# A change to a kernel

A Trainium2 kernel in raw Bass. Each change is traced through the code before it is run; then its result is given, and at the end why.

## The inputs

From the reference program:

~~~python
kernel_name = 'mk_prb_d1_jaxref_r2_6c33f7'
_drawn_inputs = setup_inputs
def setup_inputs(seed: int=0):
    np.random.seed(seed)
    _w = jnp.asarray
    def _L0_attn_setup():
        import jax, jax.numpy as jnp
        import numpy as np
        def _parallel_scan_affine(log_a, b):
            T = log_a.shape[1]
            la, bv = (log_a, b)
            stride = 1
            while stride < T:
                la_prev = jnp.roll(la, stride, axis=1).at[:, :stride, :].set(0.0)
                bv_prev = jnp.roll(bv, stride, axis=1).at[:, :stride, :].set(0.0)
                bv = jnp.exp(la) * bv_prev + bv
                la = la + la_prev
                stride *= 2
            return bv
        key = jax.random.key(seed)
        kx, kwz, kwh = jax.random.split(key, 3)
        B, T, D = (4, 2048, 512)
        x = jax.random.normal(kx, (B, T, D), dtype=jnp.float32)
        Wz = jax.random.normal(kwz, (D, D), dtype=jnp.float32) * 0.02
        bz = jnp.zeros((D,), dtype=jnp.float32)
        Wh = jax.random.normal(kwh, (D, D), dtype=jnp.float32) * 0.02
        bh = jnp.zeros((D,), dtype=jnp.float32)
        return {'x': x, 'Wz': Wz, 'bz': bz, 'Wh': Wh, 'bh': bh}
    _L0_attn_in = _L0_attn_setup()
    def _L0_ffn_setup():
        import jax, jax.numpy as jnp
        import numpy as np
        FEATURES = 512
        D_IN = 512
        def fp8_gemm_optimized(x, input_scale, kernel, kernel_scale):
            s_in = input_scale[0]
            s_k = kernel_scale[0]
            x_q = (x.astype(jnp.float32) / s_in).astype(jnp.float8_e4m3fn)
            k_q = (kernel.astype(jnp.float32) / s_k).astype(jnp.float8_e4m3fn)
            y = jnp.dot(x_q.astype(jnp.float32), k_q.astype(jnp.float32), preferred_element_type=jnp.float32)
            return y * (s_in * s_k)
        key = jax.random.key(seed)
        kx, kk, kb = jax.random.split(key, 3)
        x = jax.random.normal(kx, (4, 4096, D_IN), dtype=jnp.float32)
        limit = np.sqrt(6.0 / (D_IN + FEATURES)).astype(np.float32)
        kernel = jax.random.uniform(kk, (D_IN, FEATURES), dtype=jnp.float32, minval=-limit, maxval=limit).astype(jnp.bfloat16)
        input_scale = jnp.ones((1,), dtype=jnp.float32)
        kernel_scale = jnp.ones((1,), dtype=jnp.float32)
        bias = jnp.zeros((FEATURES,), dtype=jnp.bfloat16)
        return {'x': x, 'kernel': kernel, 'input_scale': input_scale, 'kernel_scale': kernel_scale, 'bias': bias}
    _L0_ffn_in = _L0_ffn_setup()
    _d = {'L0_attn_x': _L0_attn_in['x'], 'L0_attn_Wz': _L0_attn_in['Wz'], 'L0_attn_bz': _L0_attn_in['bz'], 'L0_attn_Wh': _L0_attn_in['Wh'], 'L0_attn_bh': _L0_attn_in['bh'], 'L0_ffn_kernel': _L0_ffn_in['kernel'], 'L0_ffn_input_scale': _L0_ffn_in['input_scale'], 'L0_ffn_kernel_scale': _L0_ffn_in['kernel_scale'], 'L0_ffn_bias': _L0_ffn_in['bias']}
    _x0 = _d['L0_attn_x']
    _d['L0_attn_x'] = jax.random.normal(jax.random.fold_in(jax.random.key(seed), 1), (4, 2048, 512), dtype=_x0.dtype)
    del _x0
    return _d
def setup_inputs(seed=0):
    import zlib
    import numpy as np
    out = dict(_drawn_inputs(seed))
    spreads = {'L0_attn_bz': (0.0, 0.8), 'L0_attn_bh': (0.0, 0.1), 'L0_ffn_bias': (0.0, 0.1)}
    factors = {}
    for name, (base, spread) in spreads.items():
        noise = np.random.default_rng([zlib.crc32(name.encode()), seed]).standard_normal(out[name].shape)
        drawn = base * np.exp(spread * noise) if base else spread * noise
        out[name] = jnp.asarray(drawn.astype(out[name].dtype))
    for name, factor in factors.items():
        out[name] = (out[name] * factor).astype(out[name].dtype)
    return out
~~~

## The kernel

This version passes the check below. Parts that the changes do not touch are left out, as marked.

~~~python
from contextlib import ExitStack
import concourse.bass as bass
from concourse import mybir
from concourse.alu_op_type import AluOpType as ALU
ACT = mybir.ActivationFunctionType
AX_X = mybir.AxisListType.X
F32, F16, BF16 = mybir.dt.float32, mybir.dt.float16, mybir.dt.bfloat16
F8, U32, I32 = mybir.dt.float8e4, mybir.dt.uint32, mybir.dt.int32
P = 128
EPS = 1e-5
A_EPS = 1e-8
XN_SCALE = 2.0 ** 10
W_TOP = 2.0 ** 14
W_LEAST = 2.0 ** -40
EXPONENT = 0x7F800000
E4M3_LEAST = 2.0 ** -6
E4M3_ROUND = 1.5 * 2.0 ** 20
E4M3_OVER = 7.33e35
SAFE_S_IN_SQUARED = 2.0 ** -6
def later(value):
    return not isinstance(value, int) or value > 0
def gated_scan_kernel(nc, x_in, wz_in, bz_in, wh_in, bh_in, kern_in, s_in_in, s_k_in, bias_in, out):
    B, SEQ, D = x_in.shape
    E = wz_in.shape[0]
    GT = 512
    TT = GT // P
    KB = D // P
    EB = E // P
    G = B * SEQ // GT
    CHUNKS = SEQ // GT
    XR = B
# ... lines 32 to 37 stand in the diff
        def ps(name, shape, dt):
            return ctx.enter_context(nc.psum_tensor(name, shape, dt))
        def sem(name):
            return ctx.enter_context(nc.semaphore(name))
        x = sb("x_ring", [P, XR, TT, D], F32)
        wnat = sb("w_natural", [P, 2, EB, D], F32)
        kern = sb("kern", [P, KB, E], BF16)
        gate_rows = sb("gate_rows", [2 * EB, P], F32)
        bias_row16 = sb("bias_row16", [EB, P], BF16)
        bias_row = sb("bias_row", [EB, P], F32)
# ... lines 48 to 53 stand in the diff
        s_product = sb("s_product", [P, 1], F32)
        s_scaled = sb("s_scaled", [P, 2], F32)
        s_inverse = sb("s_inverse", [P, 2], F32)
        row_sum = sb("row_sum", [P, 2, EB], F32)
        row_pow = sb("row_pow", [P, 2, EB], F32)
        row_low = sb("row_low", [P, 2, EB], F32)
        row_inv = sb("row_inv", [P, 2, EB], F32)
        unscale = sb("unscale", [P, 2, EB], F32)
        bh_part = sb("bh_part", [P, EB], F32)
        bh_scaled = sb("bh_scaled", [P, EB], F32)
        w_hi = sb("w_hi", [P, 2, KB, E], F16)
        w_lo = sb("w_lo", [P, 2, KB, E], F16)
        kq = sb("kq", [P, EB, KB, P], BF16)
        kv = sb("kv", [P, EB, KB, P], F32)
        km = sb("km", [P, EB, KB, P], F32)
        qv = sb("qv", [P, D], F32)
        qm = sb("qm", [P, D], F32)
        qt = sb("qt", [P, D], F32)
        qr = sb("qr", [P, D], F32)
        stats = sb("stats", [P, 4, 6], F32)
        moments = sb("moments", [P, 4, 2], F32)
# ... lines 75 to 79 left out
        n_hi = sb("n_hi", [P, 2, TT, D], F16)
        n_lo = sb("n_lo", [P, 2, TT, D], F16)
        n_q = sb("n_q", [P, 2, TT, D], BF16)
        n_bf = sb("n_bf", [P, 2, D], BF16)
        n_f8 = sb("n_f8", [P, 2, D], F8)
        x_hi = sb("x_hi", [P, 2, TT, KB, P], F16)
        x_lo = sb("x_lo", [P, 2, TT, KB, P], F16)
        x_q = sb("x_q", [P, 2, TT, KB, P], BF16)
        z = sb("z", [P, 2, GT], F32)
        one_minus_z = sb("one_minus_z", [P, 2, GT], F32)
        a = sb("a", [P, 2, GT], F32)
        b = sb("b", [P, 2, GT], F32)
        h = sb("h", [P, 2, GT], F32)
        h_last = sb("h_last", [P, B, EB], F32)
        y_bf = sb("y_bf", [P, 2, GT], BF16)
        y_biased = sb("y_biased", [P, 2, GT], BF16)
        hy = sb("hy", [P, 2, GT], F32)
        out_sb = sb("out_sb", [P, 2, TT, E], F32)
        pz = ps("pz", [P, TT, P], F32)
        ph = ps("ph", [P, 2, TT, P], F32)
        py = ps("py", [P, TT, P], F32)
        po = ps("po", [P, 2, TT, P], F32)
# ... lines 102 to 114 stand in the diff
        row_sums_ready = sem("row_sums_ready")
        w_scaled = sem("w_scaled")
        w_turned = sem("w_turned")
        w_hi_ready = sem("w_hi_ready")
        w_lo_ready = sem("w_lo_ready")
        bias_row_ready = sem("bias_row_ready")
        cols_turned = sem("cols_turned")
        cols_ready = sem("cols_ready")
        bh_ready = sem("bh_ready")
        kv_ready = sem("kv_ready")
        km_chain = sem("km_chain")
        km_ready = sem("km_ready")
        kq_chain = sem("kq_chain")
        kq_ready = sem("kq_ready")
        x_rounding = sem("x_rounding")
        sp_waited = sem("sp_waited")
        pool_waited = sem("pool_waited")
        dve_waited = sem("dve_waited")
        stats_done = sem("stats_done")
        moments_done = sem("moments_done")
        rstd_chain = sem("rstd_chain")
        shift_ready = sem("shift_ready")
        xn_ready = sem("xn_ready")
        n_bf_ready = sem("n_bf_ready")
        n_lo_ready = sem("n_lo_ready")
        n_bf_used = sem("n_bf_used")
        n_q_ready = sem("n_q_ready")
# ... lines 142 to 147 left out
        b_ready = sem("b_ready")
        h_ready = sem("h_ready")
        h_last_ready = sem("h_last_ready")
        y_ready = sem("y_ready")
        y_biased_ready = sem("y_biased_ready")
        hy_ready = sem("hy_ready")
        turned_back = sem("turned_back")
        out_ready = sem("out_ready")
        def bits(ap):
            return ap.bitcast(U32)
        def flat(ap):
            return ap.rearrange("p t c -> p (t c)")
        HEAD = 2
        ROUNDS = (G - HEAD) // B
        def all_groups(eng, group):
            for g in range(HEAD):
                group(g, g % B, g // B)
            with eng.Fori(0, ROUNDS) as c:
                for j in range(HEAD, HEAD + B):
                    group(c * B + j, j % B, c + j // B)
            for g in range(HEAD + ROUNDS * B, G):
# ... lines 169 to 174 stand in the diff
            return out[r, bass.ds(q * GT, GT), :].rearrange("(t p) d -> p t d", p=P)
        block = ctx.enter_context(nc.Block())
# ... lines 177 to 190 stand in the diff
                if later(g * EB - EB):
                    sp.wait_ge(ph_done, g * EB - EB)
                sp.sem_inc(sp_waited, 1)
                sp.dma_start_transpose(x_hi[:, i].rearrange("p t k c -> p (t k) c"), flat(n_hi[:, i])).then_inc(hi_turned[i], 16)
                sp.dma_start_transpose(x_lo[:, i].rearrange("p t k c -> p (t k) c"), flat(n_lo[:, i])).then_inc(lo_turned[i], 16)
                sp.wait_ge(n_q_ready, g * TT + TT)
                sp.sem_inc(sp_waited, 1)
                if later(g * EB - EB):
                    sp.wait_ge(py_done, g * EB - EB)
                sp.sem_inc(sp_waited, 1)
                sp.dma_start_transpose(x_q[:, i].rearrange("p t k c -> p (t k) c"), flat(n_q[:, i])).then_inc(q_turned[i], 16)
            def store(g, r, q):
# ... lines 203 to 209 stand in the diff
            def group(g, r, q):
                if later(g - 1) and there(g + 2, G):
                    sp.dma_start(x[:, (r + 2) % XR], x_rows((r + 2) % XR, q + (r + 2) // XR)).then_inc(
                        x_loaded[(r + 2) % XR], 16)
                if later(g):
                    if r:
                        store(g - 1, r - 1, q)
                    else:
                        store(g - 1, XR - 1, q - 1)
# ... lines 219 to 227 stand in the diff
            nc.gpsimd.memset(minus_half[:], -0.5).then_inc(consts_ready, 1)
            nc.gpsimd.memset(h_last[:], 0.0).then_inc(consts_ready, 1)
            pool.wait_ge(consts_ready, 3)
            nc.gpsimd.affine_select(out=ident[:], in_=ident[:], compare_op=ALU.not_equal, fill=1.0, base=0,
                                    pattern=[[-1, P]], channel_multiplier=1).then_inc(consts_ready, 1)
            def scale_of_tile(t, i):
                pool.wait_ge(moments_done, t + 1)
                if later(t - 3):
                    pool.wait_ge(xn_ready, t - 3)
                pool.sem_inc(pool_waited, 1)
                nc.gpsimd.tensor_scalar(var_eps[:, i:i + 1], moments[:, i, 1:2], XN_SCALE ** -2, EPS * XN_SCALE ** -2,
                                        ALU.mult, ALU.add).then_inc(rstd_chain, 1)
                pool.wait_ge(rstd_chain, t * 3 + 1)
                nc.gpsimd.tensor_tensor(rstd[:, i:i + 1], var_eps[:, i:i + 1], minus_half[:], ALU.pow).then_inc(rstd_chain, 1)
                pool.wait_ge(rstd_chain, t * 3 + 2)
                nc.gpsimd.tensor_tensor(mean_rstd[:, i:i + 1], moments[:, i, 0:1], rstd[:, i:i + 1],
                                        ALU.mult).then_inc(rstd_chain, 1)
                pool.wait_ge(rstd_chain, t * 3 + 3)
                pool.sem_inc(pool_waited, 1)
                nc.gpsimd.tensor_scalar(shift[:, i:i + 1], mean_rstd[:, i:i + 1], -1.0, 0.0,
                                        ALU.mult, ALU.add).then_inc(shift_ready, 1)
            def round_kernel(eb):
                pool.wait_ge(km_ready, eb + 1)
                nc.gpsimd.tensor_tensor(kv[:, eb], kv[:, eb], km[:, eb], ALU.add).then_inc(kq_chain, 1)
                pool.wait_ge(kq_chain, eb * 3 + 1)
                nc.gpsimd.tensor_tensor(kv[:, eb], kv[:, eb], km[:, eb], ALU.subtract).then_inc(kq_chain, 1)
                pool.wait_ge(kq_chain, eb * 3 + 2)
                nc.gpsimd.tensor_scalar(km[:, eb], kv[:, eb], E4M3_OVER, 0.0, ALU.mult, ALU.mult).then_inc(kq_chain, 1)
                pool.wait_ge(kq_chain, eb * 3 + 3)
# ... lines 257 to 286 stand in the diff
                    act.wait_ge(n_lo_ready, t - 3)
                nc.scalar.activation(xn[:, i], x[:, xslot, i], ACT.Identity, scale=rstd[:, i:i + 1],
                                     bias=shift[:, i:i + 1]).then_inc(xn_ready, 1)
            def high_parts(t, i, slot, turns):
# ... lines 291 to 303 stand in the diff
                    act.wait_ge(w_turned, 2 * eb + w + 1)
                    nc.scalar.activation(w_hi[:, w, :, eb * P:(eb + 1) * P], pw[:, w], ACT.Copy).then_inc(w_hi_ready, 1)
            def scale_kernel(eb):
# ... lines 307 to 335 stand in the diff
                    else:
# ... lines 337 to 357 stand in the diff
                    nc.scalar.activation(y_bf[:, eb % 2], flat(py[:]), ACT.Copy, scale=s_product[:]).then_inc(y_ready, 1)
            all_groups(act, group)
        @block.vector
        def _(dve):
            v = nc.vector
            count = [0]
            def chain(ins):
                count[0] += 1
                ins.then_inc(setup, 1)
                dve.wait_ge(setup, count[0])
            def tile_stats(t, i, xslot):
                v.bn_stats(stats[:, i], x[:, xslot, i]).then_inc(stats_done, 1)
            def tile_moments(t, i):
                dve.wait_ge(stats_done, t + 1)
                if later(t - 3):
                    dve.wait_ge(shift_ready, t - 3)
                dve.sem_inc(dve_waited, 1)
                v.bn_aggr(moments[:, i], stats[:, i]).then_inc(moments_done, 1)
            def scale_w(eb):
                dve.wait_ge(row_sums_ready, 2 * eb + 2)
                chain(v.tensor_scalar(bits(row_pow[:, :, eb]), bits(row_sum[:, :, eb]), EXPONENT, None, ALU.bitwise_and))
                chain(v.tensor_scalar(row_low[:, :, eb], row_pow[:, :, eb], W_LEAST, None, ALU.max))
                chain(v.reciprocal(row_inv[:, :, eb], row_low[:, :, eb]))
                for w in range(2):
                    v.tensor_scalar(wnat[:, w, eb], wnat[:, w, eb], row_inv[:, w, eb:eb + 1], W_TOP,
                                    ALU.mult, ALU.mult).then_inc(w_scaled, 1)
                v.tensor_scalar(unscale[:, :, eb], row_low[:, :, eb], 1.0 / (W_TOP * XN_SCALE), None, ALU.mult)
            def split_w_lo(eb):
                for w in range(2):
                    cut = slice(eb * P, (eb + 1) * P)
                    dve.wait_ge(w_hi_ready, 2 * eb + w + 1)
                    v.tensor_tensor(w_lo[:, w, :, cut], pw[:, w], w_hi[:, w, :, cut], ALU.subtract).then_inc(w_lo_ready, 1)
# ... lines 390 to 392 left out
                v.tensor_scalar(bh_scaled[:, eb:eb + 1], bh_part[:, eb:eb + 1], W_TOP * XN_SCALE, None,
                                ALU.mult).then_inc(bh_ready, 1)
            def kernel_power(eb):
                dve.wait_ge(kv_ready, eb + 1)
                v.tensor_scalar(bits(km[:, eb]), bits(kv[:, eb]), EXPONENT, None, ALU.bitwise_and).then_inc(km_chain, 1)
                dve.wait_ge(km_chain, eb + 1)
                v.tensor_scalar(km[:, eb], km[:, eb], E4M3_LEAST, E4M3_ROUND, ALU.max, ALU.mult).then_inc(km_ready, 1)
            ROUNDING = 6
            def round_e4m3(dst, src, inverse, base):
                v.tensor_scalar(qv[:], src, inverse, None, ALU.mult).then_inc(x_rounding, 1)
                dve.wait_ge(x_rounding, base + 1)
                v.tensor_scalar(bits(qm[:]), bits(qv[:]), EXPONENT, None, ALU.bitwise_and).then_inc(x_rounding, 1)
                dve.wait_ge(x_rounding, base + 2)
                v.tensor_scalar(qt[:], qm[:], E4M3_LEAST, E4M3_ROUND, ALU.max, ALU.mult).then_inc(x_rounding, 1)
                dve.wait_ge(x_rounding, base + 3)
                v.tensor_tensor(qr[:], qv[:], qt[:], ALU.add).then_inc(x_rounding, 1)
                dve.wait_ge(x_rounding, base + 4)
                v.tensor_tensor(qm[:], qr[:], qt[:], ALU.subtract).then_inc(x_rounding, 1)
                dve.wait_ge(x_rounding, base + 5)
                v.tensor_scalar(qv[:], qm[:], E4M3_OVER, 0.0, ALU.mult, ALU.mult).then_inc(x_rounding, 1)
# ... lines 413 to 447 stand in the diff
            v.reciprocal(s_inverse[:], s_scaled[:])
# ... lines 449 to 472 stand in the diff
                    dve.wait_ge(stored[r % 2], (q * 2 + r // 2) * 16)
                cut = slice(eb * P, (eb + 1) * P)
                v.tensor_tensor(out_sb[:, r % 2, :, cut], x[:, r, :, cut], po[:, eb % 2], ALU.add).then_inc(out_ready, 1)
# ... lines 476 to 483 stand in the diff
                    dve.wait_ge(z_ready, s + 1)
                    if not later(g):
# ... lines 486 to 496 stand in the diff
                        elif r:
                            add_x(s - 1, EB - 1, r - 1, q)
                        else:
                            add_x(s - 1, EB - 1, B - 1, q - 1)
                    dve.wait_ge(a_ready, s + 1)
                    dve.wait_ge(b_ready, s + 1)
                    if later(s - 3):
# ... lines 504 to 510 stand in the diff
                                    ALU.add).then_inc(y_biased_ready, 1)
                    dve.wait_ge(h_ready, s + 1)
                    dve.wait_ge(y_biased_ready, s + 1)
                    if later(s - 1):
                        dve.wait_ge(turned_back, s - 1)
# ... lines 516 to 528 stand in the diff
        @block.tensor
        def _(pe):
            def turn_w(eb):
                for w in range(2):
                    pe.wait_ge(w_scaled, 2 * eb + w + 1)
                    if eb:
                        pe.wait_ge(w_lo_ready, 2 * eb + w - 1)
                    for kb in range(KB):
                        last = pe.transpose(pw[:, w, kb], wnat[:, w, eb, kb * P:(kb + 1) * P], ident[:])
                    last.then_inc(w_turned, 1)
            def project(dst, w, eb, slot, turns):
                cut = slice(eb * P, (eb + 1) * P)
                if turns is not None:
                    pe.wait_ge(hi_turned[slot], turns * 16)
                for kb in range(KB):
                    pe.matmul(dst, w_hi[:, w, kb, cut], x_hi[:, slot, :, kb], start=(kb == 0), stop=False)
# ... lines 545 to 550 stand in the diff
            def turn_back(s, eb):
                pe.wait_ge(hy_ready, s + 1)
                if later(s - 1):
                    pe.wait_ge(out_ready, s - 1)
                for t in range(TT):
# ... lines 556 to 567 stand in the diff
                    s = g * EB + eb
                    turns = 2 * q + r // 2 + 1 if eb == 0 else None
# ... lines 570 to 579 stand in the diff
                    if later(s):
                        turn_back(s - 1, (eb - 1) % 4)
                        pe.wait_ge(y_ready, s)
                    else:
                        pe.wait_ge(cols_ready, 1)
                    if not later(g):
                        pe.wait_ge(kq_ready, eb + 1)
                    if eb == 0:
                        pe.wait_ge(q_turned[slot], turns * 16)
                    for kb in range(KB):
                        last = pe.matmul(py[:], kq[:, eb, kb], x_q[:, slot, :, kb], start=(kb == 0), stop=(kb == KB - 1))
                    last.then_inc(py_done, 1)
            all_groups(pe, group)
            turn_back(STEPS - 1, EB - 1)
_INS = ['L0_attn_x', 'L0_attn_Wz', 'L0_attn_bz', 'L0_attn_Wh', 'L0_attn_bh', 'L0_ffn_kernel',
        'L0_ffn_input_scale', 'L0_ffn_kernel_scale', 'L0_ffn_bias']
def kernel(**inputs):
    import numpy as _np
    import concourse.bacc as _bacc
    from concourse import mybir as _mybir
# ... lines 600 to 611 left out
~~~

## The check

Each version is built for the chip and then run in the instruction-level simulator with its race detector on. The run must end, and the outputs must be finite and agree with the reference within bounds. A version can fail by a data race, a semaphore race, a deadlock, NaN or inf, wrong values, a read of memory that it has not written, or a refusal by the build. The simulator fills memory that was never written with NaN and refuses most reads of bytes that still belong to an earlier tile.

## Change 1, to the kernel above

~~~diff
--- before.py
+++ after.py
@@ -32,6 +32,8 @@
     TILES, STEPS = TT * G, EB * G
     assert B == 4 and TT == 4 and KB == 4 and EB == 4 and G == 16 and CHUNKS == 4
     STATS_AHEAD, SPLIT_AHEAD = 7, 6
+    FIRST_STATS = [[TT + 1, TT + 2], [TT + 3, TT + 4], [TT + 5], [TT + 6]]
+    FIRST_SPLIT = [[TT, TT + 1], [TT + 2, TT + 3], [TT + 4], [TT + 5]]
     with ExitStack() as ctx:
         def sb(name, shape, dt):
             return ctx.enter_context(nc.sbuf_tensor(name, shape, dt))
@@ -48,6 +50,7 @@
         scales = sb("scales", [P, 2], F32)
         ident = sb("ident", [P, P], F32)
         minus_half = sb("minus_half", [P, 1], F32)
+        unused = sb("unused", [P, 1], F32)
         cols = sb("cols", [P, 3 * EB], F32)
         s_square = sb("s_square", [P, 1], F32)
         is_safe = sb("is_safe", [P, 1], I32)
@@ -102,13 +105,17 @@
         pw = ps("pw", [P, 2, KB, P], F32)
         x_loaded = [sem(f"x_loaded{i}") for i in range(XR)]
         x0_loaded = [sem(f"x0_loaded{i}") for i in range(TT)]
-        w_loaded = [[sem(f"w{w}_first"), sem(f"w{w}_rest")] for w in range(2)]
+        w_loaded = [[sem(f"w{w}_loaded{i}") for i in range(3)] for w in range(2)]
         kern_loaded = sem("kern_loaded")
-        small_loaded = sem("small_loaded")
+        scales_loaded = sem("scales_loaded")
+        rows_loaded = sem("rows_loaded")
         hi_turned = [sem(f"hi_turned{i}") for i in range(2)]
         lo_turned = [sem(f"lo_turned{i}") for i in range(2)]
         q_turned = [sem(f"q_turned{i}") for i in range(2)]
+        first_hi_turned = sem("first_hi_turned")
+        first_lo_turned = sem("first_lo_turned")
         stored = [sem(f"stored{i}") for i in range(2)]
+        last_stored = [sem(f"last_stored{i}") for i in range(EB)]
         consts_ready = sem("consts_ready")
         setup = sem("setup")
         scales_ready = sem("scales_ready")
@@ -169,6 +176,13 @@
                 group(g, g % B, g // B)
         def there(n, end):
             return not isinstance(n, int) or n < end
+        def tiles_at(g, r, q, eb, ahead, first):
+            if not later(g):
+                return [(t, t % TT, t // TT % B, t // TT // B) for t in first[eb]]
+            if not there(g * EB + eb + ahead, TILES):
+                return []
+            after = (eb + ahead) // TT
+            return [(g * EB + eb + ahead, (eb + ahead) % TT, (r + after) % B, q + (r + after) // B)]
         def x_rows(r, q):
             return x_in[r, bass.ds(q * GT, GT), :].rearrange("(t p) d -> p t d", p=P)
         def out_rows(r, q):
@@ -177,14 +191,22 @@
         @block.sync
         def _(sp):
             w_dram = [w.rearrange("(b p) d -> p b d", p=P) for w in (wz_in, wh_in)]
-            for t in range(TT):
+            def load_x0(t):
                 sp.dma_start(x[:, 0, t], x_in[0, t * P:(t + 1) * P, :]).then_inc(x0_loaded[t], 16)
-            for w in range(2):
-                sp.dma_start(wnat[:, w, 0:1], w_dram[w][:, 0:1]).then_inc(w_loaded[w][0], 16)
+            def load_w(part, blocks):
+                for w in range(2):
+                    sp.dma_start(wnat[:, w, blocks], w_dram[w][:, blocks]).then_inc(w_loaded[w][part], 16)
+            for t in range(TT - 1):
+                load_x0(t)
+            load_w(0, slice(0, 1))
+            load_x0(TT - 1)
             sp.dma_start(kern[:], kern_in.rearrange("(k p) e -> p k e", p=P)).then_inc(kern_loaded, 16)
+            load_w(1, slice(1, 2))
+            sp.dma_start(gate_rows[0:EB], bz_in.rearrange("(b p) -> b p", p=P)).then_inc(rows_loaded, 16)
+            sp.dma_start(gate_rows[EB:2 * EB], bh_in.rearrange("(b p) -> b p", p=P)).then_inc(rows_loaded, 16)
+            sp.dma_start(bias_row16[:], bias_in.rearrange("(b p) -> b p", p=P)).then_inc(rows_loaded, 16)
             sp.dma_start(x[:, 1], x_rows(1, 0)).then_inc(x_loaded[1], 16)
-            for w in range(2):
-                sp.dma_start(wnat[:, w, 1:EB], w_dram[w][:, 1:EB]).then_inc(w_loaded[w][1], 16)
+            load_w(2, slice(2, EB))
             def turn_group(g, i):
                 sp.wait_ge(n_lo_ready, g * TT + TT)
                 sp.sem_inc(sp_waited, 1)
@@ -203,7 +225,17 @@
                 sp.wait_ge(out_ready, g * EB + EB)
                 sp.sem_inc(sp_waited, 1)
                 sp.dma_start(out_rows(r, q), out_sb[:, r % 2]).then_inc(stored[r % 2], 16)
-            turn_group(0, 0)
+            pair = TT // 2
+            sp.wait_ge(n_bf_ready, pair)
+            sp.dma_start_transpose(x_hi[:, 0, 0:pair].rearrange("p t k c -> p (t k) c"), flat(n_hi[:, 0, 0:pair])).then_inc(first_hi_turned, 16)
+            sp.wait_ge(n_lo_ready, pair)
+            sp.dma_start_transpose(x_lo[:, 0, 0:pair].rearrange("p t k c -> p (t k) c"), flat(n_lo[:, 0, 0:pair])).then_inc(first_lo_turned, 16)
+            sp.wait_ge(n_bf_ready, TT)
+            sp.dma_start_transpose(x_hi[:, 0, pair:TT].rearrange("p t k c -> p (t k) c"), flat(n_hi[:, 0, pair:TT])).then_inc(hi_turned[0], 16)
+            sp.wait_ge(n_lo_ready, TT)
+            sp.dma_start_transpose(x_lo[:, 0, pair:TT].rearrange("p t k c -> p (t k) c"), flat(n_lo[:, 0, pair:TT])).then_inc(lo_turned[0], 16)
+            sp.wait_ge(n_q_ready, TT)
+            sp.dma_start_transpose(x_q[:, 0].rearrange("p t k c -> p (t k) c"), flat(n_q[:, 0])).then_inc(q_turned[0], 16)
             for r in range(2, XR):
                 sp.dma_start(x[:, r], x_rows(r, 0)).then_inc(x_loaded[r], 16)
             turn_group(1, 1)
@@ -219,9 +251,16 @@
                     if there(g + 1, G):
                         turn_group(g + 1, (r + 1) % 2)
             all_groups(sp, group)
-            store(G - 1, (G - 1) % B, (G - 1) // B)
-            for i in range(2):
-                sp.wait_ge(stored[i], 16 * (G // 2))
+            last = G - 1
+            for eb in range(EB):
+                cut = slice(eb * P, (eb + 1) * P)
+                sp.wait_ge(out_ready, last * EB + eb + 1)
+                sp.dma_start(out_rows(last % B, last // B)[:, :, cut], out_sb[:, last % 2, :, cut]).then_inc(
+                    last_stored[eb], 16)
+            sp.wait_ge(stored[0], 16 * (G // 2))
+            sp.wait_ge(stored[1], 16 * (G // 2 - 1))
+            for eb in range(EB):
+                sp.wait_ge(last_stored[eb], 16)
         @block.gpsimd
         def _(pool):
             nc.gpsimd.memset(ident[:], 0.0).then_inc(consts_ready, 1)
@@ -257,30 +296,31 @@
                 nc.gpsimd.tensor_tensor(kq[:, eb], kv[:, eb], km[:, eb], ALU.add).then_inc(kq_ready, 1)
             for t in range(TT):
                 scale_of_tile(t, t)
+            scale_of_tile(TT, 0)
             round_kernel(0)
-            for t in range(TT, STATS_AHEAD):
-                scale_of_tile(t, t % 4)
             def group(g, r, q):
                 for eb in range(EB):
                     s = g * EB + eb
+                    tiles = tiles_at(g, r, q, eb, STATS_AHEAD, FIRST_STATS)
+                    if len(tiles) == 2:
+                        scale_of_tile(*tiles[0][:2])
                     pool.wait_ge(one_minus_z_ready, s + 1)
                     if later(s - 1):
                         pool.wait_ge(h_ready, s - 1)
                     pool.sem_inc(pool_waited, 1)
                     nc.gpsimd.tensor_scalar(a[:, eb % 2], one_minus_z[:, eb % 2], 1.0, A_EPS,
                                             ALU.mult, ALU.add).then_inc(a_ready, 1)
-                    if there(s + STATS_AHEAD, TILES):
-                        scale_of_tile(s + STATS_AHEAD, (eb + STATS_AHEAD) % 4)
+                    for t, i, _, _ in tiles[-1:]:
+                        scale_of_tile(t, i)
                     if not later(g) and eb + 1 < EB:
                         round_kernel(eb + 1)
             all_groups(pool, group)
         @block.scalar
         def _(act):
-            act.dma_start(scales[:, 0:1], s_in_in.rearrange("(a b) -> a b", a=1).to_broadcast([P, 1])).then_inc(small_loaded, 16)
-            act.dma_start(scales[:, 1:2], s_k_in.rearrange("(a b) -> a b", a=1).to_broadcast([P, 1])).then_inc(small_loaded, 16)
-            act.dma_start(gate_rows[0:EB], bz_in.rearrange("(b p) -> b p", p=P)).then_inc(small_loaded, 16)
-            act.dma_start(gate_rows[EB:2 * EB], bh_in.rearrange("(b p) -> b p", p=P)).then_inc(small_loaded, 16)
-            act.dma_start(bias_row16[:], bias_in.rearrange("(b p) -> b p", p=P)).then_inc(small_loaded, 16)
+            act.dma_start(scales[:, 0:1], s_in_in.rearrange("(a b) -> a b", a=1).to_broadcast([P, 1])).then_inc(scales_loaded, 16)
+            act.dma_start(scales[:, 1:2], s_k_in.rearrange("(a b) -> a b", a=1).to_broadcast([P, 1])).then_inc(scales_loaded, 16)
+            act.wait_ge(consts_ready, 3)
+            nc.scalar.activation(unused[:], minus_half[:], ACT.Sigmoid)
             def normalise(t, i, xslot):
                 act.wait_ge(shift_ready, t + 1)
                 if later(t - 3):
@@ -291,13 +331,19 @@
                 act.wait_ge(xn_ready, t + 1)
                 if i == 0 and later(turns):
                     act.wait_ge(hi_turned[slot], turns * 16)
+                    if slot == 0 and not later(turns - 1):
+                        act.wait_ge(first_hi_turned, 16)
                 nc.scalar.activation(n_hi[:, slot, i], xn[:, i], ACT.Copy)
                 if later(t - 1):
                     act.wait_ge(n_bf_used, t - 1)
                 nc.scalar.activation(n_bf[:, i % 2], xn[:, i], ACT.Copy).then_inc(n_bf_ready, 1)
-            def sum_rows(w, eb):
-                act.wait_ge(w_loaded[w][min(eb, 1)], 16)
-                nc.scalar.activation(out_sb[:, w, eb], wnat[:, w, eb], ACT.Abs,
+            def sum_rows(eb):
+                for w in range(2):
+                    sum_row_block(w, eb)
+            def sum_row_block(w, eb):
+                act.wait_ge(w_loaded[w][min(eb, 2)], 16)
+                aside = (x_q, x_lo)[w][:, 1, eb].rearrange("p k c -> p (k c)").bitcast(BF16)
+                nc.scalar.activation(aside, wnat[:, w, eb], ACT.Abs,
                                      accum_out=row_sum[:, w, eb:eb + 1]).then_inc(row_sums_ready, 1)
             def split_w(eb):
                 for w in range(2):
@@ -307,29 +353,27 @@
                 nc.scalar.activation(kv[:, eb], kern[:, :, eb * P:(eb + 1) * P], ACT.Copy,
                                      scale=s_inverse[:, 1:2]).then_inc(kv_ready, 1)
             normalise(0, 0, 0)
+            high_parts(0, 0, 0, 0)
             normalise(1, 1, 0)
-            high_parts(0, 0, 0, 0)
+            sum_rows(0)
+            high_parts(1, 1, 0, 0)
             normalise(2, 2, 0)
-            high_parts(1, 1, 0, 0)
+            high_parts(2, 2, 0, 0)
             normalise(3, 3, 0)
-            high_parts(2, 2, 0, 0)
-            sum_rows(0, 0)
-            sum_rows(1, 0)
+            split_w(0)
             high_parts(3, 3, 0, 0)
             act.wait_ge(scales_ready, 1)
             act.wait_ge(kern_loaded, 16)
             scale_kernel(0)
-            split_w(0)
-            for eb in range(1, EB):
-                for w in range(2):
-                    sum_rows(w, eb)
-            scale_kernel(1)
-            for t in range(TT, SPLIT_AHEAD):
-                normalise(t, t % 4, 1)
-                high_parts(t, t % 4, 1, 0)
+            sum_rows(1)
             def group(g, r, q):
                 for eb in range(EB):
                     s = g * EB + eb
+                    tiles = tiles_at(g, r, q, eb, SPLIT_AHEAD, FIRST_SPLIT)
+                    if len(tiles) == 2:
+                        (t, i, tr, tq), tiles = tiles[0], tiles[1:]
+                        normalise(t, i, tr)
+                        high_parts(t, i, tr % 2, 2 * tq + tr // 2)
                     act.wait_ge(pz_done, s + 1)
                     if later(s - 1):
                         act.wait_ge(b_ready, s - 1)
@@ -337,21 +381,21 @@
                         act.wait_ge(cols_ready, 1)
                     nc.scalar.activation(z[:, eb % 2], flat(pz[:]), ACT.Sigmoid, scale=unscale[:, 0, eb:eb + 1],
                                          bias=cols[:, eb:eb + 1]).then_inc(z_ready, 1)
-                    if not later(g) and eb + 1 < EB:
-                        split_w(eb + 1)
-                    t = s + SPLIT_AHEAD
-                    i, ahead = (eb + SPLIT_AHEAD) % 4, (eb + SPLIT_AHEAD) // 4
-                    if there(t, TILES):
-                        normalise(t, i, (r + ahead) % XR)
+                    for t, i, tr, tq in tiles:
+                        normalise(t, i, tr)
                     act.wait_ge(z_ready, s + 1)
                     if later(s - 1):
                         act.wait_ge(a_ready, s - 1)
                     nc.scalar.activation(one_minus_z[:, eb % 2], z[:, eb % 2], ACT.Identity, scale=-1.0,
                                          bias=1.0).then_inc(one_minus_z_ready, 1)
-                    if there(t, TILES):
-                        high_parts(t, i, (r + ahead) % 2, 2 * q + (r + ahead) // 2)
-                    if not later(g) and eb + 2 < EB:
-                        scale_kernel(eb + 2)
+                    if not later(g) and eb + 1 < EB:
+                        split_w(eb + 1)
+                    for t, i, tr, tq in tiles:
+                        high_parts(t, i, tr % 2, 2 * tq + tr // 2)
+                    if not later(g) and eb + 1 < EB:
+                        scale_kernel(eb + 1)
+                        if eb + 2 < EB:
+                            sum_rows(eb + 2)
                     act.wait_ge(py_done, s + 1)
                     if later(s - 1):
                         act.wait_ge(y_biased_ready, s - 1)
@@ -413,35 +457,39 @@
                 dve.wait_ge(x_rounding, base + 6)
                 return v.tensor_tensor(dst, qm[:], qv[:], ALU.add)
             def low_part(t, i, slot, turns):
-                dve.wait_ge(n_bf_ready, t + 1)
                 if i == 0 and later(turns):
                     dve.wait_ge(lo_turned[slot], turns * 16)
+                    if slot == 0 and not later(turns - 1):
+                        dve.wait_ge(first_lo_turned, 16)
                 v.tensor_tensor(n_lo[:, slot, i], xn[:, i], n_hi[:, slot, i], ALU.subtract).then_inc(n_lo_ready, 1)
-            def quantise(t, i, slot, turns, safe):
+            def prepare(t, i, slot, turns):
                 with dve.If(safe == 1):
+                    dve.wait_ge(n_bf_ready, t + 1)
                     if later(t - 1):
                         dve.wait_ge(n_q_ready, t - 1)
-                        dve.sem_inc(dve_waited, 1)
+                    dve.sem_inc(dve_waited, 1)
                     v.tensor_scalar(n_f8[:, i % 2], n_bf[:, i % 2], s_inverse[:, 0:1], None, ALU.mult,
                                     saturate=False).then_inc(n_bf_used, 1)
+                    low_part(t, i, slot, turns)
                     dve.wait_ge(n_bf_used, t + 1)
                     if i == 0 and later(turns):
                         dve.wait_ge(q_turned[slot], turns * 16)
                     dve.sem_inc(dve_waited, 1)
                     v.tensor_copy(n_q[:, slot, i], n_f8[:, i % 2]).then_inc(n_q_ready, 1)
                 with dve.Else():
+                    dve.wait_ge(n_bf_ready, t + 1)
+                    low_part(t, i, slot, turns)
                     if i == 0 and later(turns):
                         dve.wait_ge(q_turned[slot], turns * 16)
                     last = round_e4m3(n_q[:, slot, i], n_bf[:, i % 2], s_inverse[:, 0:1], t * ROUNDING)
                     last.then_inc(n_bf_used, 1)
                     dve.wait_ge(n_bf_used, t + 1)
                     dve.sem_inc(n_q_ready, 1)
-            for t in range(TT):
+            for t in range(2):
                 dve.wait_ge(x0_loaded[t], 16)
                 tile_stats(t, t, 0)
                 tile_moments(t, t)
-            dve.wait_ge(small_loaded, 5 * 16)
-            v.tensor_copy(bias_row[:], bias_row16[:]).then_inc(bias_row_ready, 1)
+            dve.wait_ge(scales_loaded, 2 * 16)
             v.tensor_scalar(s_scaled[:, 0:1], scales[:, 0:1], XN_SCALE, None, ALU.mult)
             v.tensor_tensor(s_square[:], scales[:, 0:1], scales[:, 0:1], ALU.mult)
             chain(v.tensor_copy(s_scaled[:, 1:2], scales[:, 1:2]))
@@ -449,24 +497,27 @@
             v.tensor_tensor(s_product[:], scales[:, 0:1], scales[:, 1:2], ALU.mult).then_inc(scales_ready, 1)
             chain(v.tensor_scalar(is_safe[:], s_square[:], SAFE_S_IN_SQUARED, None, ALU.is_ge))
             safe = v.value_load(is_safe[0:1, 0:1], min_val=0, max_val=1)
-            for t in range(TT):
-                low_part(t, t, 0, 0)
-                quantise(t, t, 0, 0, safe)
+            for t in range(2, TT):
+                dve.wait_ge(x0_loaded[t], 16)
+                tile_stats(t, t, 0)
+                tile_moments(t, t)
+            prepare(0, 0, 0, 0)
             scale_w(0)
-            kernel_power(0)
+            prepare(1, 1, 0, 0)
+            dve.wait_ge(rows_loaded, 3 * 16)
+            v.tensor_copy(bias_row[:], bias_row16[:]).then_inc(bias_row_ready, 1)
+            prepare(2, 2, 0, 0)
+            split_w_lo(0)
             dve.wait_ge(cols_turned, 1)
             v.tensor_copy(cols[:], flat(py[:])[:, 0:3 * EB]).then_inc(cols_ready, 1)
-            split_w_lo(0)
+            dve.wait_ge(x_loaded[1], 16)
+            tile_stats(TT, 0, 1)
+            tile_moments(TT, 0)
+            prepare(3, 3, 0, 0)
+            kernel_power(0)
             dve.wait_ge(cols_ready, 1)
             scale_bh(0)
             scale_w(1)
-            dve.wait_ge(x_loaded[1], 16)
-            for t in range(TT, STATS_AHEAD):
-                tile_stats(t, t % 4, 1)
-                tile_moments(t, t % 4)
-            for t in range(TT, SPLIT_AHEAD):
-                low_part(t, t % 4, 1, 0)
-                quantise(t, t % 4, 1, 0, safe)
             def add_x(s, eb, r, q):
                 dve.wait_ge(turned_back, s + 1)
                 if eb == 0 and later(q * 2 + r // 2):
@@ -476,8 +527,16 @@
             def group(g, r, q):
                 for eb in range(EB):
                     s = g * EB + eb
+                    to_measure = tiles_at(g, r, q, eb, STATS_AHEAD, FIRST_STATS)
+                    to_split = tiles_at(g, r, q, eb, SPLIT_AHEAD, FIRST_SPLIT)
+                    if len(to_split) == 2:
+                        (t, i, tr, tq), to_split = to_split[0], to_split[1:]
+                        prepare(t, i, tr % 2, 2 * tq + tr // 2)
+                    if len(to_measure) == 2:
+                        (t, i, tr, tq), to_measure = to_measure[0], to_measure[1:]
+                        tile_stats(t, i, tr)
+                        tile_moments(t, i)
                     if not later(g) and eb + 1 < EB:
-                        kernel_power(eb + 1)
                         split_w_lo(eb + 1)
                         scale_bh(eb + 1)
                     dve.wait_ge(ph_done, s + 1)
@@ -486,11 +545,10 @@
                         dve.wait_ge(bh_ready, eb + 1)
                     v.scalar_tensor_tensor(b[:, eb % 2], flat(ph[:, eb % 2]), bh_scaled[:, eb:eb + 1], z[:, eb % 2],
                                            ALU.add, ALU.mult).then_inc(b_ready, 1)
-                    t, i, ahead = s + STATS_AHEAD, (eb + STATS_AHEAD) % 4, (eb + STATS_AHEAD) // 4
-                    if there(t, TILES):
+                    for t, i, tr, tq in to_measure:
                         if i == 0:
-                            dve.wait_ge(x_loaded[(r + ahead) % XR], (q + (r + ahead) // XR + 1 - FIRST[(r + ahead) % XR]) * 16)
-                        tile_stats(t, i, (r + ahead) % XR)
+                            dve.wait_ge(x_loaded[tr], (tq + 1 - FIRST[tr]) * 16)
+                        tile_stats(t, i, tr)
                     if later(s):
                         if eb:
                             add_x(s - 1, eb - 1, r, q)
@@ -504,7 +562,7 @@
                         dve.wait_ge(h_last_ready, s - 3)
                     v.tensor_tensor_scan(h[:, eb % 2], a[:, eb % 2], b[:, eb % 2], h_last[:, r, eb:eb + 1],
                                          ALU.mult, ALU.add).then_inc(h_ready, 1)
-                    if there(t, TILES):
+                    for t, i, tr, tq in to_measure:
                         tile_moments(t, i)
                     dve.wait_ge(y_ready, s + 1)
                     v.tensor_scalar(y_biased[:, eb % 2], y_bf[:, eb % 2], cols[:, 2 * EB + eb:2 * EB + eb + 1], None,
@@ -516,13 +574,12 @@
                     v.scalar_tensor_tensor(hy[:, eb % 2], h[:, eb % 2], unscale[:, 1, eb:eb + 1],
                                            y_biased[:, eb % 2], ALU.mult, ALU.add).then_inc(hy_ready, 1)
                     v.tensor_copy(h_last[:, r, eb:eb + 1], h[:, eb % 2, GT - 1:GT]).then_inc(h_last_ready, 1)
-                    if not later(g) and eb + 2 < EB:
-                        scale_w(eb + 2)
-                    t, i, ahead = s + SPLIT_AHEAD, (eb + SPLIT_AHEAD) % 4, (eb + SPLIT_AHEAD) // 4
-                    if there(t, TILES):
-                        slot, turns = (r + ahead) % 2, 2 * q + (r + ahead) // 2
-                        low_part(t, i, slot, turns)
-                        quantise(t, i, slot, turns, safe)
+                    if not later(g) and eb + 1 < EB:
+                        if eb + 2 < EB:
+                            scale_w(eb + 2)
+                        kernel_power(eb + 1)
+                    for t, i, tr, tq in to_split:
+                        prepare(t, i, tr % 2, 2 * tq + tr // 2)
             FIRST = [1] + [0] * (XR - 1)
             all_groups(dve, group)
             add_x(STEPS - 1, EB - 1, (G - 1) % B, (G - 1) // B)
@@ -545,6 +602,8 @@
                     pe.matmul(dst, w_lo[:, w, kb, cut], x_hi[:, slot, :, kb], start=False, stop=False)
                 if turns is not None:
                     pe.wait_ge(lo_turned[slot], turns * 16)
+                    if slot == 0 and not later(turns - 1):
+                        pe.wait_ge(first_lo_turned, 16)
                 for kb in range(KB):
                     last = pe.matmul(dst, w_hi[:, w, kb, cut], x_lo[:, slot, :, kb], start=False, stop=(kb == KB - 1))
                 return last
@@ -556,12 +615,12 @@
                     last = pe.transpose(po[:, eb % 2, t], hy[:, eb % 2, t * P:(t + 1) * P], ident[:])
                 last.then_inc(turned_back, 1)
             pe.wait_ge(consts_ready, 4)
-            pe.wait_ge(small_loaded, 5 * 16)
+            turn_w(0)
+            pe.wait_ge(rows_loaded, 3 * 16)
             small = flat(py[:])
             pe.transpose(small[:, 0:2 * EB], gate_rows[:], ident[0:2 * EB, 0:2 * EB])
             pe.wait_ge(bias_row_ready, 1)
             pe.transpose(small[:, 2 * EB:3 * EB], bias_row[:], ident[0:EB, 0:EB]).then_inc(cols_turned, 1)
-            turn_w(0)
             def group(g, r, q):
                 slot = r % 2
                 for eb in range(EB):
@@ -570,10 +629,14 @@
                     if later(s):
                         pe.wait_ge(z_ready, s)
                     if not later(g):
-                        pe.wait_ge(w_lo_ready, 2 * eb + 2)
+                        pe.wait_ge(w_lo_ready, 2 * eb + 1)
+                        if eb == 0:
+                            pe.wait_ge(first_hi_turned, 16)
                     project(pz[:], 0, eb, slot, turns).then_inc(pz_done, 1)
                     if not later(g) and eb + 1 < EB:
                         turn_w(eb + 1)
+                    if not later(g):
+                        pe.wait_ge(w_lo_ready, 2 * eb + 2)
                     if later(s - 1):
                         pe.wait_ge(b_ready, s - 1)
                     project(ph[:, eb % 2], 1, eb, slot, None).then_inc(ph_done, 1)
~~~

### Trace

1. Hunks in order.
- Constants: `FIRST_STATS` and `FIRST_SPLIT` list the tiles handled in group 0.
- Buffers and semaphores: `unused` [P,1] F32 is added. `w_loaded` goes to three parts per weight. `small_loaded` splits into `scales_loaded` and `rows_loaded`. `first_hi_turned`, `first_lo_turned` and four `last_stored` are new.
- `tiles_at` replaces the per-engine tile arithmetic.
- SP: loads are reordered and row loads move here. Group 0's hi/lo transposes are cut into two halves. The last store is cut into four.
- Pool: only tile 4 is scaled in setup, and group 0 carries the rest.
- ACT: an early Sigmoid is added. The scratch of `sum_rows` moves from `out_sb` to `x_q`/`x_lo` slot 1. Setup and group 0 are reordered.
- DVE: `low_part` moves inside `prepare`, under If/Else. Setup is reordered and `kernel_power`/`scale_w` go to the end of a step.
- PE: `turn_w(0)` comes first, the `w_lo_ready` wait is split in two, and there are waits on the first halves.

2. Tile coverage. Stats: 0..3 and 4 in setup, then 5,6 | 7,8 | 9 | 10, then g=1, eb=0 gives 4+7=11. Split: 0..3 in setup, then 4,5 | 6,7 | 8 | 9, then 4+6=10. A middle trip with eb=2, ahead 7 gives `after`=2, i=1, as in the removed arithmetic. At g=15, s+7 reaches 64 from eb=0 (67), so the list is empty and `tiles[-1:]` is empty too. The early stats tiles are 5 and 7, neither with i==0, so skipping the `x_loaded` check there loses nothing: slot 1 was waited for in setup. Tile 8 goes through `if i == 0` and waits for `x_loaded[2]` at 16.

3. Loads. Does each wait have its count? `rows_loaded` takes three DMAs and both readers wait for 48. `scales_loaded` takes two and DVE waits for 32. `w_loaded[w][min(eb, 2)]` maps blocks 0, 1, 2 and 3 to parts 0, 1, 2 and 2, and part 2 covers `slice(2, EB)`. All waits ask for the full total, which is what the Trainium skill's DMA page requires. These DMAs stand before SP's first wait, so none of them is stuck behind a transpose.

4. The early Sigmoid reads `minus_half`. `consts_ready` reaches 3 only after the three Pool memsets, since `affine_select` is itself behind that wait. The bytes are written, and `unused` has no reader. Its 4 bytes are small growth.

5. Split transposes. `sp.wait_ge(n_bf_ready, pair)` is taken to cover `n_hi` tiles 0 and 1. The `n_hi` Copy has no increment of its own, but the `n_bf` Copy follows it on ACT, whose queue the skill's PSUM page calls strict FIFO; `low_part` has always read `n_hi` on this same signal. Shapes: `n_hi[:,0,0:2]` flattens to [128,1024] and the target is [128,8,128]. All transposes are on SP's one stream, so the two-stream corruption does not arise.
PE at g=0, eb=0 waits `first_hi_turned` in `group` and `hi_turned[0]` in `project`; turns=1, so `not later(turns - 1)` holds and `first_lo_turned` is waited for too. The ph projection follows on the same engine.

6. Who overwrites `n_hi`/`n_lo` slot 0? Tile 8: tr=2, tq=0, turns=1, a Python int. `high_parts` waits `hi_turned[0]` 16 and `first_hi_turned` 16; `low_part` waits both lo semaphores. The hi transpose no longer follows the n_lo signal, so could ACT overwrite `n_hi[0,0]` before DVE has read it? `normalise(8)` waits `n_lo_ready` 5, which is past tile 0, so that is ordered.

7. New scratch. `aside` is `x_q[:,1,eb]` or `x_lo[:,1,eb]`, 512 two-byte elements in SBUF, legal for ACT; `accum_out` stays F32. The dangerous one is `sum_rows(3)`, issued at the end of eb=1, after `high_parts(7)` on ACT. `turn_group(1,1)` writes `x_lo[:,1]` once `n_lo_ready` is 8. What keeps it after the scratch write? DVE at the end of eb=1 runs `scale_w(3)`, which waits `row_sums_ready` 8, then `kernel_power(2)`, then `prepare(7)`, which gives the eighth `n_lo_ready`. The chain ACT, DVE, SP is complete, and x_q waits still longer. PE reads slot 1 only after those transposes.

8. `prepare`. In the If branch: n_bf_ready t+1, n_q_ready t-1, write n_f8 and raise `n_bf_used`, then `low_part`, then wait `n_bf_used` t+1 and `q_turned`, then n_q. The f8 slot i%2 was last read by n_q of t-2, covered by n_q_ready t-1. The Else branch also waits n_bf_ready before `low_part`. Each branch gives one n_lo_ready, one n_bf_used and one n_q_ready per tile. `safe` is assigned by `value_load` before the first call. The input scale is 1, so the If branch runs.

9. Setup for deadlock. ACT: normalise 0, high 0, normalise 1, sums 0, high 1, normalise 2, high 2 (n_bf_used 1), normalise 3, split_w(0), high 3 (n_bf_used 2), scale_kernel(0), sums 1.
DVE: prepare 0, scale_w(0) (sums 0), prepare 1, bias_row, prepare 2 (high 2), split_w_lo(0), cols, tile 4, prepare 3 (high 3), kernel_power(0), scale_w(1).
PE: turn_w(0) needs scale_w(0), which precedes it. `split_w` needs only turn_w(0). `cols_turned` needs bias_row, already made after prepare 1. `kernel_power(0)` needs scale_kernel(0), which follows high 3, and high 3 needs only prepare 1. There is no cycle.

10. Group 0, eb=0. ACT normalises tile 4 (shift_ready 5 from Pool's setup) and DVE prepares it. DVE measures 5, and Pool scales 5 after `round_kernel(0)`. ACT takes pz, z, tile 5, one_minus_z, then `split_w(1)`. PE has run `turn_w(1)` between pz and ph: w_scaled 3 and 4 are from setup, w_lo_ready 1 and 2 are met. DVE's `split_w_lo(1)` waits w_hi_ready 3, and nothing ACT does before it needs DVE beyond moments 6. `high_parts(5)` needs n_bf_used 4, from prepare 3. y_ready 1 comes after scale_kernel(1) and sums 2, whose loads are independent. DVE then closes with scale_w(2), kernel_power(1) and prepare 5.

11. eb=1 and eb=2. At eb=1, tile 6 was scaled by Pool in eb=0. `split_w(2)` needs scale_w(2), already done. PE's py needs kq_ready 2, from Pool's `round_kernel(1)`, fed by kernel_power(1). `x_loaded[2]` is issued before SP blocks in `turn_group(1,1)`. At eb=2, tile 8's shift comes from Pool at eb=1; `split_w(3)` needs scale_w(3); kernel_power(3) gets kv 4 from scale_kernel(3) in the same step. Every edge points backward.

12. PSUM and weights. pz uses w=0 only, so w_lo_ready 2·eb+1 suffices; w_hi for w=0 is behind it through w_hi_ready. `turn_w` rewrites bank w of `pw` only past w_lo_ready 2·eb+w-1 of its own eb, i.e. the previous block's DVE read. `unscale` of block eb is written before `split_w_lo(eb)` on DVE, so ACT sees it through PE.

13. Tail. The last group uses slot 1. Its four stores wait out_ready 61..64 and take disjoint columns. `stored[1]` gets groups 1..13 odd, seven, so 112; `stored[0]` gets 128. `add_x` for g=15 waits 112 as well.

14. Hidden lines (390-392, semaphore names, xn) leave `scale_bh` partly unseen; its printed inputs are ready earlier. No fault has been found. The riskiest new access is the scratch in `x_lo`/`x_q` slot 1, closed by `dve.wait_ge(row_sums_ready, 2 * eb + 2)` ahead of `prepare(7)`. The forecast is a pass.

Verdict before the run: it passes the check (chance of passing: 86 in 100).

### Result

The version passed the check.

## Why change 1 passed

A near version deadlocked:

~~~text
DeadlockException: Deadlock detected!
simulate(): machine quiescent with 33 timeline(s) still parked — deadlock:
  core 0 I-1100: parked on SemWait { wait: SyncWait { sync_type: semaphore, id: 155, ant_name: Some("shift_ready"), wait_mode: sem_ge_imm, wait_value: Some(6), wait_reg: None }, receive_overhead_ns: 4 }
  core 0 I-1953: parked on SemWait { wait: SyncWait { sync_type: semaphore, id: 137, ant_name: Some("w_hi_ready"), wait_mode: sem_ge_imm, wait_value: Some(3), wait_reg: None }, receive_overhead_ns: 7 }
[cut]
~~~

From that version to this one:

~~~diff
--- before.py
+++ after.py
@@ -302,4 +302,7 @@
                 for eb in range(EB):
                     s = g * EB + eb
+                    tiles = tiles_at(g, r, q, eb, STATS_AHEAD, FIRST_STATS)
+                    if len(tiles) == 2:
+                        scale_of_tile(*tiles[0][:2])
                     pool.wait_ge(one_minus_z_ready, s + 1)
                     if later(s - 1):
@@ -308,5 +311,5 @@
                     nc.gpsimd.tensor_scalar(a[:, eb % 2], one_minus_z[:, eb % 2], 1.0, A_EPS,
                                             ALU.mult, ALU.add).then_inc(a_ready, 1)
-                    for t, i, _, _ in tiles_at(g, r, q, eb, STATS_AHEAD, FIRST_STATS):
+                    for t, i, _, _ in tiles[-1:]:
                         scale_of_tile(t, i)
                     if not later(g) and eb + 1 < EB:
@@ -340,5 +343,6 @@
             def sum_row_block(w, eb):
                 act.wait_ge(w_loaded[w][min(eb, 2)], 16)
-                nc.scalar.activation(out_sb[:, w, eb], wnat[:, w, eb], ACT.Abs,
+                aside = (x_q, x_lo)[w][:, 1, eb].rearrange("p k c -> p (k c)").bitcast(BF16)
+                nc.scalar.activation(aside, wnat[:, w, eb], ACT.Abs,
                                      accum_out=row_sum[:, w, eb:eb + 1]).then_inc(row_sums_ready, 1)
             def split_w(eb):
~~~

The tightest place is tile 5 in group 0, step 0. ACT runs `for t, i, tr, tq in tiles:` / `normalise(t, i, tr)` before it writes `one_minus_z`, and `normalise` opens with `act.wait_ge(shift_ready, t + 1)`, here 6. Pool must therefore scale tile 5 without first needing that `one_minus_z`. `FIRST_STATS[0]` is [5, 6], so `if len(tiles) == 2:` / `scale_of_tile(*tiles[0][:2])` does tile 5 ahead of `pool.wait_ge(one_minus_z_ready, s + 1)`; `tiles[-1:]` leaves tile 6 for afterwards. Step 1 repeats this with tile 7.

The near version scaled both tiles after that wait. Pool then waited for `one_minus_z_ready` 1 while ACT, ahead of producing it, waited for `shift_ready` 6. The message prints that wait: I-1100 on `shift_ready` 6. I-1953 on `w_hi_ready` 3 fits `split_w_lo(1)` on DVE, held because ACT's `split_w(1)` comes after `one_minus_z`. Pool's own parked line is not among those printed, so its side is read from the code.

The deciding rule comes from the code and the message: each engine's waits stand in its program order, so two that need each other's later increments never clear.

On a chip. No chip run of this version is shown, and a pass in the simulator leaves that open.

The trace in hindsight. The forecast was right. Step 10 decided it: "Pool scales 5 after `round_kernel(0)`". It did not quote the line that puts this ahead of Pool's `one_minus_z_ready` wait, and step 14 named a different access as riskiest.

False details: Step 1, "only tile 4 is scaled in setup": the loop over `range(TT)` also scales tiles 0 to 3. Step 1, "`kernel_power`/`scale_w` go to the end of a step": only `kernel_power` moved, since the removed lines already had `scale_w(eb + 2)` after the `h_last` copy. Step 3, "These DMAs stand before SP's first wait": the two scale loads are `act.dma_start`. Step 9, "high 3 needs only prepare 1": it also waits for `xn_ready` 4 and follows `split_w(0)`.

The pass settles, for the simulator, the cycle hunt in steps 9 to 11. Step 14 rested partly on left-out lines.

To carry over. When setup work on several engines is moved into a shared loop step, check for each moved item that its producer stands before any wait on the step's own result if the consumer needs it before making that result.
